# A change to a kernel

A Trainium2 kernel in Tile for eight cores. Each change is traced through the code before it is run; then its result is given, and at the end why.

## The inputs

From the reference program:

~~~python
kernel_name = 'mk_seq_preln_d1_jaxref_r8_7dae99'
_drawn_inputs = setup_float32
def setup_float32(seed: int=0):
    np.random.seed(seed)
    _w = jnp.asarray
    def _L0_attn_setup():
        import jax, jax.numpy as jnp
        import numpy as np
        import math
        DIM_EMB = 128
        DIM_QK = 128
        DIM_V = 128
        NORM_FACT = 1.0 / math.sqrt(DIM_EMB)
        key = jax.random.key(0)
        k0, k1, k2, k3 = jax.random.split(key, 4)
        x = jax.random.normal(k0, (4, 512, DIM_EMB), dtype=jnp.float32)
        s = 1.0 / math.sqrt(DIM_EMB)
        Wq = jax.random.uniform(k1, (DIM_QK, DIM_EMB), jnp.float32, -s, s)
        Wk = jax.random.uniform(k2, (DIM_QK, DIM_EMB), jnp.float32, -s, s)
        Wv = jax.random.uniform(k3, (DIM_V, DIM_EMB), jnp.float32, -s, s)
        return {'x': x, 'Wq': Wq, 'Wk': Wk, 'Wv': Wv}
    _L0_attn_in = _L0_attn_setup()
    def _L0_ffn_setup():
        import jax, jax.numpy as jnp
        import numpy as np
        B, S, D, E = (4, 256, 128, 8)
        H = 2 * D
        key = jax.random.key(0)
        ks = jax.random.split(key, 7)
        s_d = 1.0 / np.sqrt(D)
        s_h = 1.0 / np.sqrt(H)
        return {'x': jax.random.normal(ks[0], (B, S, D), dtype=jnp.float32), 'w_router': jax.random.normal(ks[1], (D, E), dtype=jnp.float32) * s_d, 'b_router': jnp.zeros((E,), dtype=jnp.float32), 'w1': jax.random.normal(ks[2], (E, D, H), dtype=jnp.float32) * s_d, 'b1': jnp.zeros((E, H), dtype=jnp.float32), 'w2': jax.random.normal(ks[3], (E, H, D), dtype=jnp.float32) * s_h, 'b2': jnp.zeros((E, D), dtype=jnp.float32)}
    _L0_ffn_in = _L0_ffn_setup()
    _d = {'L0_attn_x': _L0_attn_in['x'], 'L0_attn_Wq': _L0_attn_in['Wq'], 'L0_attn_Wk': _L0_attn_in['Wk'], 'L0_attn_Wv': _L0_attn_in['Wv'], 'L0_ffn_w_router': _L0_ffn_in['w_router'], 'L0_ffn_b_router': _L0_ffn_in['b_router'], 'L0_ffn_w1': _L0_ffn_in['w1'], 'L0_ffn_b1': _L0_ffn_in['b1'], 'L0_ffn_w2': _L0_ffn_in['w2'], 'L0_ffn_b2': _L0_ffn_in['b2']}
    _x0 = _d['L0_attn_x']
    _d['L0_attn_x'] = jax.random.normal(jax.random.fold_in(jax.random.key(0), 1), (4, 1024, 128), dtype=_x0.dtype)
    del _x0
    return _d
def setup_float32(seed=0):
    import zlib
    import numpy as np
    out = dict(_drawn_inputs(seed))
    spreads = {'L0_ffn_b_router': (0.0, 0.1), 'L0_ffn_b1': (0.0, 0.305), 'L0_ffn_b2': (0.0, 0.1)}
    factors = {}
    for name, (base, spread) in spreads.items():
        noise = np.random.default_rng([zlib.crc32(name.encode()), seed]).standard_normal(out[name].shape)
        drawn = base * np.exp(spread * noise) if base else spread * noise
        out[name] = jnp.asarray(drawn.astype(out[name].dtype))
    for name, factor in factors.items():
        out[name] = (out[name] * factor).astype(out[name].dtype)
    return out
def setup_inputs():
    return {k: jnp.asarray(v).astype(jnp.bfloat16) for k, v in setup_float32(0).items()}
~~~

## The kernel

This version passes the check below.

~~~python
import math
import concourse.bass as bass
from concourse import mybir
from concourse.kernels.custom_comms.operand import get_peer_info
from concourse.libnrt import PhysicalAddress, logical_to_physical_core_id
BF = mybir.dt.bfloat16
F32 = mybir.dt.float32
ACTF = mybir.ActivationFunctionType
ALU = mybir.AluOpType
AX = mybir.AxisListType
EPS = 1e-5
R128 = math.sqrt(128.0)
def input_shard_spec():
    return {"L0_attn_x": (("core_a", "core_b"), None, None)}
def kernel(tc, ins, outs):
    nc = tc.nc
    out = outs[0]
    x = ins["L0_attn_x"]
    with (
        tc.sbuf_pool(name="const", bufs=1) as cp,
        tc.sbuf_pool(name="work", bufs=1) as wp,
        tc.psum_pool(name="ps", bufs=1) as pp,
    ):
        def acc(name, dt=F32):
            return pp.tile([128, 512 if dt == F32 else 1024], dt, name=name, tag="acc", bufs=4)
        def big(name, dt=F32):
            return pp.tile([128, 1024], dt, name=name, tag="big", bufs=2)
        x_sb = wp.tile([128, 8, 128], BF, name="x_sb")
        xv = x[0].rearrange("(h g p j) d -> h p g (j d)", h=2, g=2, p=128, j=2)
        for h, eng in ((0, nc.sync), (1, nc.scalar)):
            eng.dma_start(
                out=x_sb[:, 4 * h : 4 * h + 4, :].rearrange("p (g j) d -> p g (j d)", g=2), in_=xv[h])
        nc.scalar.preload_act_table_set("natural_log_exp_and_others")
        pid_pe = nc.tensor.partition_id()
        half_pe = pid_pe % 2
        pid_v = nc.vector.partition_id()
        half_v = pid_v % 2
        wq = cp.tile([128, 128], BF, name="wq")
        wk = cp.tile([128, 128], BF, name="wk")
        wv = cp.tile([128, 128], BF, name="wv")
        nc.sync.dma_start(out=wq[:], in_=ins["L0_attn_Wq"][:, :])
        nc.sync.dma_start(out=wk[:], in_=ins["L0_attn_Wk"][:, :])
        nc.sync.dma_start(out=wv[:], in_=ins["L0_attn_Wv"][:, :])
        w1 = cp.tile([128, 8, 256], BF, name="w1")
        nc.sync.dma_start(out=w1[:], in_=ins["L0_ffn_w1"].rearrange("e d h -> d e h"))
        w2 = cp.tile([128, 8, 2, 128], BF, name="w2")
        nc.sync.dma_start(out=w2[:], in_=ins["L0_ffn_w2"].rearrange("e (p c) d -> p e c d", c=2))
        wr = cp.tile([128, 8], BF, name="wr")
        nc.sync.dma_start(out=wr[:], in_=ins["L0_ffn_w_router"][:, :])
        epsc = cp.tile([128, 1], F32, name="epsc")
        nc.gpsimd.memset(epsc[:], EPS)
        ident = cp.tile([128, 128], BF, name="ident")
        nc.gpsimd.memset(ident[:], 0.0)
        nc.gpsimd.affine_select(
            out=ident[:], in_=ident[:], compare_op=ALU.not_equal, fill=1.0, base=0,
            pattern=[[-1, 128]], channel_multiplier=1,
        )
        b2p = cp.tile([128, 128], BF, name="b2p")
        nc.gpsimd.memset(b2p[:], 0.0)
        b1n = cp.tile([8, 256], BF, name="b1n")
        nc.gpsimd.dma_start(out=b1n[:], in_=ins["L0_ffn_b1"][:, :])
        br = cp.tile([128, 8], BF, name="br")
        nc.gpsimd.dma_start(out=br[:], in_=ins["L0_ffn_b_router"][:].partition_broadcast(128))
        nc.gpsimd.dma_start(out=b2p[0:8, :], in_=ins["L0_ffn_b2"][:, :])
        evec = cp.tile([128, 128], BF, name="evec")
        nc.gpsimd.iota(evec[:], pattern=[[0, 128]], base=0, channel_multiplier=1,
                       allow_small_or_imprecise_dtypes=True)
        every = [wp.tile([128, 7, 256], BF, name=f"every{g}") for g in range(2)]
        for g in range(2):
            nc.gpsimd.memset(every[g][:].bitcast(F32) if False else every[g][:], 0.0)
        zz = cp.tile([128, 512], BF, name="zz")
        nc.vector.memset(zz[:], 0.0)
        def warm(n, name, src=None):
            d_ps = acc(name)
            r = zz[:] if src is None else src
            for _ in range(n):
                nc.tensor.matmul(d_ps[:, 0:512], lhsT=r[:, 0:128], rhs=r[:, 0:512], start=True, stop=True)
        warm(8, "warm0")
        a_ps = acc("a_ps")
        nc.tensor.matmul(a_ps[:, 0:128], lhsT=wq[:], rhs=wk[:], start=True, stop=True)
        a_sb = cp.tile([128, 128], BF, name="a_sb")
        nc.scalar.copy(a_sb[:], a_ps[:, 0:128])
        wvt_ps = acc("wvt_ps", BF)
        nc.tensor.transpose(wvt_ps[:, 0:128], wv[:], ident[:])
        wvt = cp.tile([128, 128], BF, name="wvt")
        nc.scalar.activation(wvt[:], wvt_ps[:, 0:128], ACTF.Copy, scale=1.0 / R128)
        st = wp.tile([128, 8, 3], F32, name="st")
        rs = wp.tile([128, 8], F32, name="rs")
        rl = wp.tile([128, 8], F32, name="rl")
        nm = wp.tile([128, 8], F32, name="nm")
        xh = wp.tile([128, 8, 128], BF, name="xh")
        xt_ps = acc("xt_ps", BF)
        xt = wp.tile([128, 1024], BF, name="xt")
        for h in range(2):
            hs = slice(4 * h, 4 * h + 4)
            for g in range(2 * h, 2 * h + 2):
                nc.vector.bn_stats(
                    out=st[:, 2 * g : 2 * g + 2, :].rearrange("p t s -> p (t s)"),
                    in_=x_sb[:, 2 * g : 2 * g + 2, :].rearrange("p t d -> p d t"),
                )
            nc.scalar.activation(rl[:, hs], st[:, hs, 2], ACTF.Ln, bias=epsc[:], scale=1.0 / 128.0)
            nc.scalar.activation(rs[:, hs], rl[:, hs], ACTF.Exp, scale=-0.5)
        for h in range(2):
            hs = slice(4 * h, 4 * h + 4)
            nc.vector.scalar_tensor_tensor(out=nm[:, hs], in0=st[:, hs, 1], scalar=-1.0, in1=rs[:, hs],
                                           op0=ALU.mult, op1=ALU.mult)
            for j in range(4 * h, 4 * h + 4):
                if j % 4 >= 2:
                    nc.scalar.activation(xh[:, j, :], x_sb[:, j, :], ACTF.Identity,
                                         bias=nm[:, j : j + 1], scale=rs[:, j : j + 1])
                else:
                    nc.vector.tensor_scalar(
                        out=xh[:, j, :], in0=x_sb[:, j, :], scalar1=st[:, j, 1:2],
                        scalar2=rs[:, j : j + 1], op0=ALU.subtract, op1=ALU.mult,
                    )
                nc.tensor.transpose(xt_ps[:, j * 128 : (j + 1) * 128], xh[:, j, :], ident[:])
        for h in range(2):
            nc.vector.tensor_copy(xt[:, 512 * h : 512 * h + 512], xt_ps[:, 512 * h : 512 * h + 512])
        b1_ps = acc("b1_ps", BF)
        for c in range(2):
            nc.tensor.transpose(
                b1_ps[:, c * 8 : c * 8 + 8],
                b1n[:].rearrange("e (p c) -> e c p", c=2)[:, c, :],
                ident[0:8, 0:8],
            )
        b1t = cp.tile([128, 2, 8], F32, name="b1t")
        g_ps = acc("g_ps")
        nc.tensor.matmul(g_ps[:], lhsT=a_sb[:], rhs=xt[:, bass.ds(half_pe * 512, 512)],
                         start=True, stop=True)
        gt = wp.tile([128, 512], BF, name="gt")
        nc.scalar.copy(gt[:, 0:256], g_ps[:, 0:256])
        nc.vector.tensor_copy(gt[:, 256:512], g_ps[:, 256:512])
        va = wp.tile([128, 8, 129], BF, name="va")
        nc.gpsimd.memset(va[:, :, 128:129], 1.0)
        for h in range(2):
            v_ps = acc(f"v_ps{h}")
            for j in range(4):
                k = 4 * h + j
                nc.tensor.matmul(v_ps[:, j * 128 : (j + 1) * 128], lhsT=xt[:, k * 128 : (k + 1) * 128], rhs=wvt[:],
                                 start=True, stop=True)
            nc.vector.tensor_copy(va[:, 4 * h : 4 * h + 4, 0:128],
                                  v_ps[:].rearrange("p (a b) -> p a b", a=4))
        nc.vector.tensor_copy(b1t[:], b1_ps[:, 0:16].rearrange("p (c e) -> p c e", c=2))
        h1 = wp.tile([128, 4, 128], F32, name="h1")
        rc = wp.tile([128, 4], F32, name="rc")
        xown = wp.tile([128, 4, 128], BF, name="xown")
        nc.vector.tensor_copy(xown[:], x_sb[:, bass.ds(half_v * 4, 4), :])
        st2 = wp.tile([128, 4, 3], F32, name="st2")
        rs2 = wp.tile([128, 4], F32, name="rs2")
        rl2 = wp.tile([128, 4], F32, name="rl2")
        x2 = wp.tile([128, 4, 128], BF, name="x2")
        x2t = wp.tile([128, 512], BF, name="x2t")
        pt = wp.tile([128, 2, 8, 256], BF, name="pt")
        for q in range(2):
            for kk in range(2):
                lt_ps = big(f"lt_ps{q}{kk}")
                for k4 in range(4):
                    k = kk * 4 + k4
                    nc.tensor.matmul(lt_ps[:, k4 * 256 : (k4 + 1) * 256], lhsT=xt[:, k * 128 : (k + 1) * 128],
                                     rhs=gt[:, q * 256 : (q + 1) * 256], start=True, stop=True)
                nc.scalar.activation(pt[:, q, 4 * kk : 4 * kk + 4, :].rearrange("p a b -> p (a b)"), lt_ps[:],
                                     ACTF.Exp)
            for i in range(2):
                t = 2 * q + i
                o_ps = acc(f"o_ps{t}")
                for k in range(8):
                    nc.tensor.matmul(o_ps[:, 0:129], lhsT=pt[:, q, k, i * 128 : (i + 1) * 128], rhs=va[:, k, :],
                                     start=(k == 0), stop=(k == 7))
                nc.vector.reciprocal(rc[:, t : t + 1], o_ps[:, 128:129])
                nc.vector.scalar_tensor_tensor(
                    out=h1[:, t, :], in0=o_ps[:, 0:128], scalar=rc[:, t : t + 1], in1=xown[:, t, :],
                    op0=ALU.mult, op1=ALU.add)
            qs = slice(2 * q, 2 * q + 2)
            nc.vector.bn_stats(
                out=st2[:, qs, :].rearrange("p t s -> p (t s)"),
                in_=h1[:, qs, :].rearrange("p t d -> p d t"),
            )
            nc.scalar.activation(rl2[:, qs], st2[:, qs, 2], ACTF.Ln, bias=epsc[:], scale=1.0 / 128.0)
            nc.scalar.activation(rs2[:, qs], rl2[:, qs], ACTF.Exp, scale=-0.5)
            x2t_ps = acc(f"x2t_ps{q}", BF)
            for t in range(2 * q, 2 * q + 2):
                nc.vector.tensor_scalar(
                    out=x2[:, t, :], in0=h1[:, t, :], scalar1=st2[:, t, 1:2],
                    scalar2=rs2[:, t : t + 1], op0=ALU.subtract, op1=ALU.mult)
                nc.tensor.transpose(x2t_ps[:, (t - 2 * q) * 128 : (t - 2 * q + 1) * 128], x2[:, t, :], ident[:])
            nc.vector.tensor_copy(x2t[:, 256 * q : 256 * q + 256], x2t_ps[:, 0:256])
        r_ps = acc("r_ps")
        for t in range(4):
            nc.tensor.matmul(r_ps[:, t * 8 : t * 8 + 8], lhsT=x2t[:, t * 128 : (t + 1) * 128], rhs=wr[:],
                             start=True, stop=True)
        lg = wp.tile([128, 4, 8], F32, name="lg")
        nc.vector.tensor_tensor(out=lg[:], in0=r_ps[:, 0:32].rearrange("p (a b) -> p a b", a=4),
                                in1=br[:].unsqueeze(1).to_broadcast([128, 4, 8]), op=ALU.add)
        lmx = wp.tile([128, 4], F32, name="lmx")
        nc.vector.tensor_reduce(out=lmx[:], in_=lg[:], axis=AX.X, op=ALU.max)
        oh = wp.tile([128, 4, 128], BF, name="oh")
        nc.gpsimd.memset(oh[:], 0.0)
        dl = wp.tile([128, 4, 8], F32, name="dl")
        nc.vector.tensor_tensor(out=dl[:], in0=lg[:], in1=lmx[:].unsqueeze(2).to_broadcast([128, 4, 8]),
                                op=ALU.subtract)
        nc.vector.tensor_scalar(out=oh[:, :, 0:8], in0=dl[:], scalar1=0.0, scalar2=None, op0=ALU.is_equal)
        ex = wp.tile([128, 4, 8], F32, name="ex")
        nc.scalar.activation(ex[:], dl[:], ACTF.Exp)
        pr = wp.tile([128, 4], F32, name="pr")
        prs = wp.tile([128, 4], F32, name="prs")
        oht_ps = acc("oht_ps", BF)
        for t in range(4):
            nc.tensor.transpose(oht_ps[:, t * 128 : (t + 1) * 128], oh[:, t, :], ident[:])
        oht = wp.tile([128, 512], BF, name="oht")
        nc.vector.tensor_copy(oht[:], oht_ps[:, 0:512])
        ix_ps = acc("ix_ps")
        nc.tensor.matmul(ix_ps[:], lhsT=evec[:], rhs=oht[:], start=True, stop=True)
        ixb = wp.tile([128, 512], BF, name="ixb")
        nc.vector.tensor_copy(ixb[:], ix_ps[:])
        hm = wp.tile([128, 16, 512], BF, name="hm")
        for e in range(8):
            mk = wp.tile([128, 512], BF, name=f"mk{e}", tag="mk", bufs=4)
            nc.vector.tensor_scalar(out=mk[:], in0=ixb[:], scalar1=float(e), scalar2=None, op0=ALU.is_equal)
            for c in range(2):
                n = 2 * e + c
                h_ps = acc(f"h_ps{n}")
                nc.tensor.matmul(h_ps[:], lhsT=w1[:].rearrange("p e (h c) -> p e c h", c=2)[:, e, c, :],
                                 rhs=x2t[:], start=True, stop=True)
                hr = wp.tile([128, 512], BF, name=f"hr{n}", tag="hr", bufs=8)
                if n % 5 == 4:
                    nc.vector.tensor_scalar(out=hr[:], in0=h_ps[:], scalar1=b1t[:, c, e : e + 1], scalar2=0.0,
                                            op0=ALU.add, op1=ALU.max)
                else:
                    nc.scalar.activation(hr[:], h_ps[:], ACTF.Relu, bias=b1t[:, c, e : e + 1])
                nc.vector.tensor_tensor(out=hm[:, n, :], in0=hr[:], in1=mk[:], op=ALU.mult)
        nc.vector.tensor_reduce(out=prs[:], in_=ex[:], axis=AX.X, op=ALU.add)
        nc.vector.reciprocal(pr[:], prs[:])
        fin = [wp.tile([128, 256], BF, name=f"fin{g}") for g in range(2)]
        y_ps = [big(f"y_ps{q}") for q in range(2)]
        for t in range(4):
            yj = y_ps[t // 2][:, (t % 2) * 512 : (t % 2) * 512 + 128]
            nc.tensor.matmul(yj, lhsT=oht[:, t * 128 : (t + 1) * 128], rhs=b2p[:], start=True, stop=False)
            for n in range(16):
                nc.tensor.matmul(yj, lhsT=hm[:, n, t * 128 : (t + 1) * 128], rhs=w2[:, n // 2, n % 2, :],
                                 start=False, stop=(n == 15))
            nc.vector.scalar_tensor_tensor(
                out=fin[t // 2][:, (t % 2) * 128 : (t % 2) * 128 + 128], in0=yj, scalar=pr[:, t : t + 1],
                in1=h1[:, t, :], op0=ALU.mult, op1=ALU.add)
        ov = out.rearrange("b s d -> (b s d)").rearrange("(r g p f) -> g p r f", r=8, g=2, p=128)
        with tc.collective(replica_groups=[list(range(8))], shared_outs=[e[:] for e in every], sems=2) as cc:
            for arm in tc.SwitchCoreId([mybir.EngineType.Pool], n=128):
                rank = arm.logical % 8
                base = arm.logical - rank
                pas = [PhysicalAddress.from_phys(logical_to_physical_core_id(base + r, arm.node_id_4),
                                                 node_id=arm.node_id_4) for r in range(8)]
                for g in range(2):
                    if rank:
                        peer = get_peer_info(pas[rank], pas[0])
                        cc.remote_dma(every[g][:, rank - 1, :], fin[g][:], remote_sem=cc.sems[g],
                                      pid=peer.peer_pid, routing_id=peer.peer_routing_id, dma_engine_mask=peer.peer_dma_mask)
                    else:
                        if g == 0:
                            cc.wait_entry_barrier(synchronizes=[e[:] for e in every])
                        inc = sum(bin(get_peer_info(pas[r], pas[0]).peer_dma_mask).count("1")
                                  for r in range(1, 8))
                        cc.wait_inc(cc.sems[g], inc, acquire=[every[g][:]])
        for g in range(2):
            nc.sync.dma_start(out=ov[g][:, 0, :], in_=fin[g][:])
            nc.sync.dma_start(out=ov[g][:, 1:8, :], in_=every[g][:])
~~~

## The check

Each version is built for the chip and then run in the instruction-level simulator with its race detector on. The run must end, and the outputs must be finite and agree with the reference within bounds. A version can fail by a data race, a semaphore race, a deadlock, NaN or inf, wrong values, a read of memory that it has not written, or a refusal by the build. The simulator fills memory that was never written with NaN and refuses most reads of bytes that still belong to an earlier tile. Tile gives a tile its slot at its first write; tiles of one tag take their slots in the order in which the code first writes them, while other ready work may be reordered; a deadlock over slots is found when the kernel is built.

## Change 1, to the kernel above

~~~diff
--- before.py
+++ after.py
@@ -9,6 +9,11 @@
 ALU = mybir.AluOpType
 AX = mybir.AxisListType
 EPS = 1e-5
+BIG = 1e30
+I32 = mybir.dt.int32
+NP = 2
+ON_DVE = {(0, 3, 1), (0, 6, 1), (1, 2, 1), (1, 3, 1), (1, 4, 1), (1, 5, 1), (1, 6, 1)}
+ENG = (mybir.EngineType.PE, mybir.EngineType.Activation, mybir.EngineType.DVE)
 R128 = math.sqrt(128.0)
 def input_shard_spec():
     return {"L0_attn_x": (("core_a", "core_b"), None, None)}
@@ -31,10 +36,8 @@
             eng.dma_start(
                 out=x_sb[:, 4 * h : 4 * h + 4, :].rearrange("p (g j) d -> p g (j d)", g=2), in_=xv[h])
         nc.scalar.preload_act_table_set("natural_log_exp_and_others")
-        pid_pe = nc.tensor.partition_id()
-        half_pe = pid_pe % 2
-        pid_v = nc.vector.partition_id()
-        half_v = pid_v % 2
+        half_pe = nc.tensor.partition_id() % 2
+        half_g = nc.gpsimd.partition_id() % 2
         wq = cp.tile([128, 128], BF, name="wq")
         wk = cp.tile([128, 128], BF, name="wk")
         wv = cp.tile([128, 128], BF, name="wv")
@@ -42,11 +45,15 @@
         nc.sync.dma_start(out=wk[:], in_=ins["L0_attn_Wk"][:, :])
         nc.sync.dma_start(out=wv[:], in_=ins["L0_attn_Wv"][:, :])
         w1 = cp.tile([128, 8, 256], BF, name="w1")
+        w2 = cp.tile([128, 8, 2, 128], BF, name="w2")
+        wr = cp.tile([128, 8], BF, name="wr")
+        nc.sync.dma_start(out=w2[:], in_=ins["L0_ffn_w2"].rearrange("e (p c) d -> p e c d", c=2))
         nc.sync.dma_start(out=w1[:], in_=ins["L0_ffn_w1"].rearrange("e d h -> d e h"))
-        w2 = cp.tile([128, 8, 2, 128], BF, name="w2")
-        nc.sync.dma_start(out=w2[:], in_=ins["L0_ffn_w2"].rearrange("e (p c) d -> p e c d", c=2))
-        wr = cp.tile([128, 8], BF, name="wr")
         nc.sync.dma_start(out=wr[:], in_=ins["L0_ffn_w_router"][:, :])
+        zz = cp.tile([128, 512], BF, name="zz")
+        nc.vector.memset(zz[:], 0.0)
+        ones = cp.tile([128, 128], BF, name="ones")
+        nc.vector.memset(ones[:], 1.0)
         epsc = cp.tile([128, 1], F32, name="epsc")
         nc.gpsimd.memset(epsc[:], EPS)
         ident = cp.tile([128, 128], BF, name="ident")
@@ -55,41 +62,17 @@
             out=ident[:], in_=ident[:], compare_op=ALU.not_equal, fill=1.0, base=0,
             pattern=[[-1, 128]], channel_multiplier=1,
         )
-        b2p = cp.tile([128, 128], BF, name="b2p")
-        nc.gpsimd.memset(b2p[:], 0.0)
-        b1n = cp.tile([8, 256], BF, name="b1n")
-        nc.gpsimd.dma_start(out=b1n[:], in_=ins["L0_ffn_b1"][:, :])
-        br = cp.tile([128, 8], BF, name="br")
-        nc.gpsimd.dma_start(out=br[:], in_=ins["L0_ffn_b_router"][:].partition_broadcast(128))
-        nc.gpsimd.dma_start(out=b2p[0:8, :], in_=ins["L0_ffn_b2"][:, :])
-        evec = cp.tile([128, 128], BF, name="evec")
-        nc.gpsimd.iota(evec[:], pattern=[[0, 128]], base=0, channel_multiplier=1,
-                       allow_small_or_imprecise_dtypes=True)
-        every = [wp.tile([128, 7, 256], BF, name=f"every{g}") for g in range(2)]
-        for g in range(2):
-            nc.gpsimd.memset(every[g][:].bitcast(F32) if False else every[g][:], 0.0)
-        zz = cp.tile([128, 512], BF, name="zz")
-        nc.vector.memset(zz[:], 0.0)
-        def warm(n, name, src=None):
+        def warm(n, name):
             d_ps = acc(name)
-            r = zz[:] if src is None else src
             for _ in range(n):
-                nc.tensor.matmul(d_ps[:, 0:512], lhsT=r[:, 0:128], rhs=r[:, 0:512], start=True, stop=True)
+                nc.tensor.matmul(d_ps[:, 0:512], lhsT=zz[:, 0:128], rhs=zz[:], start=True, stop=True)
         warm(8, "warm0")
-        a_ps = acc("a_ps")
-        nc.tensor.matmul(a_ps[:, 0:128], lhsT=wq[:], rhs=wk[:], start=True, stop=True)
-        a_sb = cp.tile([128, 128], BF, name="a_sb")
-        nc.scalar.copy(a_sb[:], a_ps[:, 0:128])
-        wvt_ps = acc("wvt_ps", BF)
-        nc.tensor.transpose(wvt_ps[:, 0:128], wv[:], ident[:])
-        wvt = cp.tile([128, 128], BF, name="wvt")
-        nc.scalar.activation(wvt[:], wvt_ps[:, 0:128], ACTF.Copy, scale=1.0 / R128)
         st = wp.tile([128, 8, 3], F32, name="st")
         rs = wp.tile([128, 8], F32, name="rs")
         rl = wp.tile([128, 8], F32, name="rl")
         nm = wp.tile([128, 8], F32, name="nm")
         xh = wp.tile([128, 8, 128], BF, name="xh")
-        xt_ps = acc("xt_ps", BF)
+        xt_ps = [acc(f"xt_ps{h}", BF) for h in range(2)]
         xt = wp.tile([128, 1024], BF, name="xt")
         for h in range(2):
             hs = slice(4 * h, 4 * h + 4)
@@ -104,64 +87,158 @@
             hs = slice(4 * h, 4 * h + 4)
             nc.vector.scalar_tensor_tensor(out=nm[:, hs], in0=st[:, hs, 1], scalar=-1.0, in1=rs[:, hs],
                                            op0=ALU.mult, op1=ALU.mult)
-            for j in range(4 * h, 4 * h + 4):
-                if j % 4 >= 2:
+            for j, eng in ((4 * h + 3, "p"), (4 * h + 2, "a"), (4 * h, "v"), (4 * h + 1, "v")):
+                if eng == "a":
                     nc.scalar.activation(xh[:, j, :], x_sb[:, j, :], ACTF.Identity,
                                          bias=nm[:, j : j + 1], scale=rs[:, j : j + 1])
                 else:
-                    nc.vector.tensor_scalar(
+                    (nc.vector if eng == "v" else nc.gpsimd).tensor_scalar(
                         out=xh[:, j, :], in0=x_sb[:, j, :], scalar1=st[:, j, 1:2],
                         scalar2=rs[:, j : j + 1], op0=ALU.subtract, op1=ALU.mult,
                     )
-                nc.tensor.transpose(xt_ps[:, j * 128 : (j + 1) * 128], xh[:, j, :], ident[:])
-        for h in range(2):
-            nc.vector.tensor_copy(xt[:, 512 * h : 512 * h + 512], xt_ps[:, 512 * h : 512 * h + 512])
-        b1_ps = acc("b1_ps", BF)
-        for c in range(2):
-            nc.tensor.transpose(
-                b1_ps[:, c * 8 : c * 8 + 8],
-                b1n[:].rearrange("e (p c) -> e c p", c=2)[:, c, :],
-                ident[0:8, 0:8],
-            )
-        b1t = cp.tile([128, 2, 8], F32, name="b1t")
-        g_ps = acc("g_ps")
-        nc.tensor.matmul(g_ps[:], lhsT=a_sb[:], rhs=xt[:, bass.ds(half_pe * 512, 512)],
-                         start=True, stop=True)
+            for j in range(4 * h, 4 * h + 4):
+                nc.tensor.transpose(xt_ps[h][:, (j % 4) * 128 : (j % 4 + 1) * 128], xh[:, j, :], ident[:])
+            if h:
+                nc.scalar.copy(xt[:, 512:1024], xt_ps[1][:, 0:512])
+            else:
+                nc.vector.tensor_copy(xt[:, 0:512], xt_ps[0][:, 0:512])
+        a_ps = acc("a_ps")
+        nc.tensor.matmul(a_ps[:, 0:128], lhsT=wq[:], rhs=wk[:], start=True, stop=True)
+        a_sb = cp.tile([128, 128], BF, name="a_sb")
+        nc.scalar.copy(a_sb[:], a_ps[:, 0:128])
+        wvt_ps = acc("wvt_ps", BF)
+        nc.tensor.transpose(wvt_ps[:, 0:128], wv[:], ident[:])
+        wvt = cp.tile([128, 128], BF, name="wvt")
+        nc.scalar.activation(wvt[:], wvt_ps[:, 0:128], ACTF.Copy, scale=1.0 / R128)
         gt = wp.tile([128, 512], BF, name="gt")
-        nc.scalar.copy(gt[:, 0:256], g_ps[:, 0:256])
-        nc.vector.tensor_copy(gt[:, 256:512], g_ps[:, 256:512])
+        for q, cpy in ((0, nc.scalar.copy), (1, nc.vector.tensor_copy)):
+            g_ps = acc(f"g_ps{q}")
+            nc.tensor.matmul(g_ps[:, 0:256], lhsT=a_sb[:], rhs=xt[:, bass.ds(half_pe * 512 + q * 256, 256)],
+                             start=True, stop=True)
+            cpy(gt[:, 256 * q : 256 * q + 256], g_ps[:, 0:256])
         va = wp.tile([128, 8, 129], BF, name="va")
         nc.gpsimd.memset(va[:, :, 128:129], 1.0)
-        for h in range(2):
-            v_ps = acc(f"v_ps{h}")
-            for j in range(4):
-                k = 4 * h + j
-                nc.tensor.matmul(v_ps[:, j * 128 : (j + 1) * 128], lhsT=xt[:, k * 128 : (k + 1) * 128], rhs=wvt[:],
-                                 start=True, stop=True)
-            nc.vector.tensor_copy(va[:, 4 * h : 4 * h + 4, 0:128],
-                                  v_ps[:].rearrange("p (a b) -> p a b", a=4))
-        nc.vector.tensor_copy(b1t[:], b1_ps[:, 0:16].rearrange("p (c e) -> p c e", c=2))
+        def values():
+            for h in range(2):
+                v_ps = acc(f"v_ps{h}")
+                for j in range(4):
+                    k = 4 * h + j
+                    nc.tensor.matmul(v_ps[:, j * 128 : (j + 1) * 128], lhsT=xt[:, k * 128 : (k + 1) * 128],
+                                     rhs=wvt[:], start=True, stop=True)
+                nc.vector.tensor_copy(va[:, 4 * h : 4 * h + 4, 0:128],
+                                      v_ps[:].rearrange("p (a b) -> p a b", a=4))
+        b1n = cp.tile([8, 256], BF, name="b1n")
+        nc.gpsimd.dma_start(out=b1n[:], in_=ins["L0_ffn_b1"][:, :])
+        b2p = cp.tile([128, 128], BF, name="b2p")
+        nc.gpsimd.memset(b2p[:], 0.0)
+        nc.gpsimd.dma_start(out=b2p[0:8, :], in_=ins["L0_ffn_b2"][:, :])
+        brp = cp.tile([128, 8], BF, name="brp")
+        nc.gpsimd.memset(brp[:], 0.0)
+        nc.gpsimd.dma_start(out=brp[0:1, :], in_=ins["L0_ffn_b_router"][:].unsqueeze(0))
+        xown = wp.tile([128, 4, 128], BF, name="xown")
+        nc.gpsimd.tensor_copy(xown[:], x_sb[:, bass.ds(half_g * 4, 4), :])
+        rev = cp.tile([128, 2, 8], F32, name="rev")
+        nc.gpsimd.iota(rev[:], pattern=[[0, 2], [-1, 8]], base=8, channel_multiplier=0,
+                       allow_small_or_imprecise_dtypes=True)
+        pv = cp.tile([128, 1], F32, name="pv")
+        nc.gpsimd.memset(pv[:], -1.0)
+        for r0 in (0, 32):
+            nc.gpsimd.iota(pv[r0 : r0 + 8, :], pattern=[[0, 1]], base=8, channel_multiplier=-1,
+                           allow_small_or_imprecise_dtypes=True)
+        sel = cp.tile([128, 128], BF, name="sel")
+        nc.gpsimd.memset(sel[:], 0.0)
+        for r0 in (0, 32):
+            nc.gpsimd.tensor_copy(sel[0:8, r0 : r0 + 8], ident[0:8, 0:8])
+        noth = cp.tile([128, 8, 8], BF, name="noth")
+        nc.gpsimd.memset(noth[:], -1.0)
+        nc.gpsimd.affine_select(out=noth[:], in_=noth[:], compare_op=ALU.not_equal, fill=0.0, base=0,
+                                pattern=[[1, 8], [-1, 8]], channel_multiplier=0)
+        eye = cp.tile([8, 8], F32, name="eye")
+        nc.gpsimd.tensor_copy(eye[:], ident[0:8, 0:8])
+        neg = cp.tile([8, 8], F32, name="neg")
+        nc.gpsimd.tensor_scalar(out=neg[:], in0=eye[:], scalar1=-1.0, scalar2=BIG, op0=ALU.add, op1=ALU.mult)
+        pen = cp.tile([128, NP, 2, 128], BF, name="pen")
+        nc.gpsimd.memset(pen[:], 0.0)
+        for e in range(NP):
+            nc.gpsimd.tensor_scalar(
+                out=pen[0:8, e, :, :], in0=b1n[:].rearrange("e (p c) -> e c p", c=2),
+                scalar1=eye[:, e : e + 1], scalar2=neg[:, e : e + 1], op0=ALU.mult, op1=ALU.add)
+        radj = cp.tile([128, 8, 2, 128], BF, name="radj")
+        nc.gpsimd.memset(radj[:], 0.0)
+        b1t = cp.tile([128, 2, 8], F32, name="b1t")
+        tab = cp.tile([128, 128], BF, name="tab")
+        def bias_tables():
+            b1_ps = acc("b1_ps", BF)
+            for c in range(2):
+                nc.tensor.transpose(
+                    b1_ps[:, c * 8 : c * 8 + 8],
+                    b1n[:].rearrange("e (p c) -> e c p", c=2)[:, c, :],
+                    ident[0:8, 0:8],
+                )
+            nc.vector.tensor_copy(b1t[:], b1_ps[:, 0:16].rearrange("p (c e) -> p c e", c=2))
+            rb1 = cp.tile([128, 8, 2], BF, name="rb1")
+            nc.gpsimd.tensor_scalar(out=rb1[:].rearrange("p e c -> p c e"), in0=b1t[:], scalar1=0.0, scalar2=None,
+                                    op0=ALU.max)
+            for r0 in (0, 32):
+                nc.gpsimd.tensor_tensor(
+                    out=radj[:, NP:8, :, r0 : r0 + 8],
+                    in0=rb1[:, NP:8, :].unsqueeze(3).to_broadcast([128, 8 - NP, 2, 8]),
+                    in1=noth[:, NP:8, :].unsqueeze(2).to_broadcast([128, 8 - NP, 2, 8]), op=ALU.mult)
+            t_ps = acc("t_ps")
+            nc.tensor.matmul(t_ps[:, 0:128], lhsT=sel[:], rhs=b2p[:], start=True, stop=False)
+            for e in range(NP, 8):
+                for c in range(2):
+                    nc.tensor.matmul(t_ps[:, 0:128], lhsT=radj[:, e, c, :], rhs=w2[:, e, c, :],
+                                     start=False, stop=(e == 7 and c == 1))
+            nc.vector.tensor_copy(tab[:], t_ps[:, 0:128])
+            nc.vector.tensor_tensor(out=tab[32:40, :], in0=t_ps[32:40, 0:128], in1=tab[32:40, :], op=ALU.subtract)
         h1 = wp.tile([128, 4, 128], F32, name="h1")
         rc = wp.tile([128, 4], F32, name="rc")
-        xown = wp.tile([128, 4, 128], BF, name="xown")
-        nc.vector.tensor_copy(xown[:], x_sb[:, bass.ds(half_v * 4, 4), :])
         st2 = wp.tile([128, 4, 3], F32, name="st2")
         rs2 = wp.tile([128, 4], F32, name="rs2")
         rl2 = wp.tile([128, 4], F32, name="rl2")
         x2 = wp.tile([128, 4, 128], BF, name="x2")
         x2t = wp.tile([128, 512], BF, name="x2t")
         pt = wp.tile([128, 2, 8, 256], BF, name="pt")
-        for q in range(2):
+        lmx = wp.tile([128, 4], F32, name="lmx")
+        dl = wp.tile([128, 4, 8], F32, name="dl")
+        sl = wp.tile([128, 4, 8], F32, name="sl")
+        ixc = wp.tile([128, 4], BF, name="ixc")
+        ex = wp.tile([128, 4, 8], F32, name="ex")
+        pr = wp.tile([128, 4], F32, name="pr")
+        prs = wp.tile([128, 4], F32, name="prs")
+        oht = wp.tile([128, 512], BF, name="oht")
+        x2m = wp.tile([128, 2, 8, 256], BF, name="x2m")
+        hm = wp.tile([128, 2, 8, 2, 256], BF, name="hm")
+        fin = [wp.tile([128, 256], BF, name=f"fin{g}") for g in range(2)]
+        every = [wp.tile([128, 7, 256], BF, name=f"every{g}") for g in range(2)]
+        dg = wp.tile([128, 4, 128], BF, name="dg")
+        mx = wp.tile([128, 4], F32, name="mx")
+        def true_max():
+            for t in range(4):
+                l_ps = big(f"l_ps{t}")
+                for kk in range(2):
+                    nc.tensor.matmul(l_ps[:, kk * 512 : kk * 512 + 512], lhsT=gt[:, t * 128 : (t + 1) * 128],
+                                     rhs=xt[:, kk * 512 : kk * 512 + 512], start=True, stop=True)
+                nc.vector.tensor_reduce(out=mx[:, t : t + 1], in_=l_ps[:], axis=AX.X, op=ALU.max, negate=True)
+                nc.vector.tensor_scalar(out=dg[:, t, :], in0=ident[:], scalar1=mx[:, t : t + 1], scalar2=None,
+                                        op0=ALU.mult)
+        def logits(q, tm):
             for kk in range(2):
                 lt_ps = big(f"lt_ps{q}{kk}")
                 for k4 in range(4):
                     k = kk * 4 + k4
-                    nc.tensor.matmul(lt_ps[:, k4 * 256 : (k4 + 1) * 256], lhsT=xt[:, k * 128 : (k + 1) * 128],
-                                     rhs=gt[:, q * 256 : (q + 1) * 256], start=True, stop=True)
+                    reg = lt_ps[:, k4 * 256 : (k4 + 1) * 256]
+                    nc.tensor.matmul(reg, lhsT=xt[:, k * 128 : (k + 1) * 128],
+                                     rhs=gt[:, q * 256 : (q + 1) * 256], start=True, stop=not tm)
+                    if tm:
+                        nc.tensor.matmul(reg, lhsT=ones[:], rhs=dg[:, 2 * q : 2 * q + 2, :].rearrange("p a b -> p (a b)"),
+                                         start=False, stop=True)
                 nc.scalar.activation(pt[:, q, 4 * kk : 4 * kk + 4, :].rearrange("p a b -> p (a b)"), lt_ps[:],
                                      ACTF.Exp)
-            for i in range(2):
-                t = 2 * q + i
+        def mix(q):
+            for t in range(2 * q, 2 * q + 2):
+                i = t % 2
                 o_ps = acc(f"o_ps{t}")
                 for k in range(8):
                     nc.tensor.matmul(o_ps[:, 0:129], lhsT=pt[:, q, k, i * 128 : (i + 1) * 128], rhs=va[:, k, :],
@@ -170,6 +247,7 @@
                 nc.vector.scalar_tensor_tensor(
                     out=h1[:, t, :], in0=o_ps[:, 0:128], scalar=rc[:, t : t + 1], in1=xown[:, t, :],
                     op0=ALU.mult, op1=ALU.add)
+        def norm2(q):
             qs = slice(2 * q, 2 * q + 2)
             nc.vector.bn_stats(
                 out=st2[:, qs, :].rearrange("p t s -> p (t s)"),
@@ -184,63 +262,127 @@
                     scalar2=rs2[:, t : t + 1], op0=ALU.subtract, op1=ALU.mult)
                 nc.tensor.transpose(x2t_ps[:, (t - 2 * q) * 128 : (t - 2 * q + 1) * 128], x2[:, t, :], ident[:])
             nc.vector.tensor_copy(x2t[:, 256 * q : 256 * q + 256], x2t_ps[:, 0:256])
-        r_ps = acc("r_ps")
-        for t in range(4):
-            nc.tensor.matmul(r_ps[:, t * 8 : t * 8 + 8], lhsT=x2t[:, t * 128 : (t + 1) * 128], rhs=wr[:],
-                             start=True, stop=True)
-        lg = wp.tile([128, 4, 8], F32, name="lg")
-        nc.vector.tensor_tensor(out=lg[:], in0=r_ps[:, 0:32].rearrange("p (a b) -> p a b", a=4),
-                                in1=br[:].unsqueeze(1).to_broadcast([128, 4, 8]), op=ALU.add)
-        lmx = wp.tile([128, 4], F32, name="lmx")
-        nc.vector.tensor_reduce(out=lmx[:], in_=lg[:], axis=AX.X, op=ALU.max)
-        oh = wp.tile([128, 4, 128], BF, name="oh")
-        nc.gpsimd.memset(oh[:], 0.0)
-        dl = wp.tile([128, 4, 8], F32, name="dl")
-        nc.vector.tensor_tensor(out=dl[:], in0=lg[:], in1=lmx[:].unsqueeze(2).to_broadcast([128, 4, 8]),
-                                op=ALU.subtract)
-        nc.vector.tensor_scalar(out=oh[:, :, 0:8], in0=dl[:], scalar1=0.0, scalar2=None, op0=ALU.is_equal)
-        ex = wp.tile([128, 4, 8], F32, name="ex")
-        nc.scalar.activation(ex[:], dl[:], ACTF.Exp)
-        pr = wp.tile([128, 4], F32, name="pr")
-        prs = wp.tile([128, 4], F32, name="prs")
-        oht_ps = acc("oht_ps", BF)
-        for t in range(4):
-            nc.tensor.transpose(oht_ps[:, t * 128 : (t + 1) * 128], oh[:, t, :], ident[:])
-        oht = wp.tile([128, 512], BF, name="oht")
-        nc.vector.tensor_copy(oht[:], oht_ps[:, 0:512])
-        ix_ps = acc("ix_ps")
-        nc.tensor.matmul(ix_ps[:], lhsT=evec[:], rhs=oht[:], start=True, stop=True)
-        ixb = wp.tile([128, 512], BF, name="ixb")
-        nc.vector.tensor_copy(ixb[:], ix_ps[:])
-        hm = wp.tile([128, 16, 512], BF, name="hm")
-        for e in range(8):
-            mk = wp.tile([128, 512], BF, name=f"mk{e}", tag="mk", bufs=4)
-            nc.vector.tensor_scalar(out=mk[:], in0=ixb[:], scalar1=float(e), scalar2=None, op0=ALU.is_equal)
+        ixp = {}
+        def router(q):
+            qs = slice(2 * q, 2 * q + 2)
+            r_ps = acc(f"r_ps{q}")
+            for t in range(2):
+                rr = r_ps[:, t * 8 : t * 8 + 8]
+                nc.tensor.matmul(rr, lhsT=x2t[:, q * 256 + t * 128 : q * 256 + (t + 1) * 128], rhs=wr[:],
+                                 start=True, stop=False)
+                nc.tensor.matmul(rr, lhsT=ones[:], rhs=brp[:], start=False, stop=True)
+            lg = r_ps[:, 0:16].rearrange("p (a b) -> p a b", a=2)
+            nc.vector.tensor_reduce(out=lmx[:, qs], in_=lg, axis=AX.X, op=ALU.max)
+            nc.vector.tensor_tensor(out=dl[:, qs, :], in0=lg, in1=lmx[:, qs].unsqueeze(2).to_broadcast([128, 2, 8]),
+                                    op=ALU.subtract)
+            nc.vector.scalar_tensor_tensor(out=sl[:, qs, :], in0=dl[:, qs, :], scalar=0.0, in1=rev[:],
+                                           op0=ALU.is_equal, op1=ALU.mult)
+            nc.vector.tensor_reduce(out=ixc[:, qs], in_=sl[:, qs, :], axis=AX.X, op=ALU.max)
+            ix_ps = acc(f"ix_ps{q}")
+            for t in range(2):
+                nc.tensor.matmul(ix_ps[:, t * 128 : (t + 1) * 128],
+                                 lhsT=ixc[:, 2 * q + t : 2 * q + t + 1].to_broadcast([128, 128]), rhs=ident[:],
+                                 start=True, stop=True)
+            nc.vector.tensor_scalar(out=oht[:, q * 256 : q * 256 + 256], in0=ix_ps[:, 0:256], scalar1=pv[:],
+                                    scalar2=None, op0=ALU.is_equal)
+            nc.scalar.activation(ex[:, qs, :], dl[:, qs, :], ACTF.Exp)
+            ixp[q] = ix_ps
+        def prob(q):
+            qs = slice(2 * q, 2 * q + 2)
+            nc.vector.tensor_reduce(out=prs[:, qs], in_=ex[:, qs, :], axis=AX.X, op=ALU.add)
+            nc.vector.reciprocal(pr[:, qs], prs[:, qs])
+        def masked(q, e):
+            if e >= NP:
+                nc.vector.scalar_tensor_tensor(
+                    out=x2m[:, q, e, :], in0=ixp[q][:, 0:256], scalar=float(8 - e),
+                    in1=x2t[:, 256 * q : 256 * q + 256], op0=ALU.is_equal, op1=ALU.mult)
+        def layer1(q, e):
+            h_ps = acc(f"h_ps{q}{e}")
+            w1e = w1[:].rearrange("p e (h c) -> p e c h", c=2)
             for c in range(2):
-                n = 2 * e + c
-                h_ps = acc(f"h_ps{n}")
-                nc.tensor.matmul(h_ps[:], lhsT=w1[:].rearrange("p e (h c) -> p e c h", c=2)[:, e, c, :],
-                                 rhs=x2t[:], start=True, stop=True)
-                hr = wp.tile([128, 512], BF, name=f"hr{n}", tag="hr", bufs=8)
-                if n % 5 == 4:
-                    nc.vector.tensor_scalar(out=hr[:], in0=h_ps[:], scalar1=b1t[:, c, e : e + 1], scalar2=0.0,
+                hc = h_ps[:, c * 256 : c * 256 + 256]
+                if e < NP:
+                    nc.tensor.matmul(hc, lhsT=w1e[:, e, c, :], rhs=x2t[:, 256 * q : 256 * q + 256],
+                                     start=True, stop=False)
+                    nc.tensor.matmul(hc, lhsT=pen[:, e, c, :], rhs=oht[:, 256 * q : 256 * q + 256],
+                                     start=False, stop=True)
+                else:
+                    nc.tensor.matmul(hc, lhsT=w1e[:, e, c, :], rhs=x2m[:, q, e, :], start=True, stop=True)
+            if e < NP:
+                nc.scalar.activation(hm[:, q, e, :, :].rearrange("p c n -> p (c n)"), h_ps[:], ACTF.Relu)
+                return
+            for c in range(2):
+                hc = h_ps[:, c * 256 : c * 256 + 256]
+                if (q, e, c) in ON_DVE:
+                    nc.vector.tensor_scalar(out=hm[:, q, e, c, :], in0=hc, scalar1=b1t[:, c, e : e + 1], scalar2=0.0,
                                             op0=ALU.add, op1=ALU.max)
                 else:
-                    nc.scalar.activation(hr[:], h_ps[:], ACTF.Relu, bias=b1t[:, c, e : e + 1])
-                nc.vector.tensor_tensor(out=hm[:, n, :], in0=hr[:], in1=mk[:], op=ALU.mult)
-        nc.vector.tensor_reduce(out=prs[:], in_=ex[:], axis=AX.X, op=ALU.add)
-        nc.vector.reciprocal(pr[:], prs[:])
-        fin = [wp.tile([128, 256], BF, name=f"fin{g}") for g in range(2)]
-        y_ps = [big(f"y_ps{q}") for q in range(2)]
-        for t in range(4):
-            yj = y_ps[t // 2][:, (t % 2) * 512 : (t % 2) * 512 + 128]
-            nc.tensor.matmul(yj, lhsT=oht[:, t * 128 : (t + 1) * 128], rhs=b2p[:], start=True, stop=False)
-            for n in range(16):
-                nc.tensor.matmul(yj, lhsT=hm[:, n, t * 128 : (t + 1) * 128], rhs=w2[:, n // 2, n % 2, :],
-                                 start=False, stop=(n == 15))
-            nc.vector.scalar_tensor_tensor(
-                out=fin[t // 2][:, (t % 2) * 128 : (t % 2) * 128 + 128], in0=yj, scalar=pr[:, t : t + 1],
-                in1=h1[:, t, :], op0=ALU.mult, op1=ALU.add)
+                    nc.scalar.activation(hm[:, q, e, c, :], hc, ACTF.Relu, bias=b1t[:, c, e : e + 1])
+        yp = {}
+        def layer2(q, e):
+            if e == 0:
+                yp[q] = big(f"y_ps{q}")
+            for t in range(2):
+                yt = yp[q][:, t * 512 : t * 512 + 128]
+                if e == 0:
+                    nc.tensor.matmul(yt, lhsT=oht[:, q * 256 + t * 128 : q * 256 + (t + 1) * 128], rhs=tab[:],
+                                     start=True, stop=False)
+                for c in range(2):
+                    nc.tensor.matmul(yt, lhsT=hm[:, q, e, c, t * 128 : (t + 1) * 128], rhs=w2[:, e, c, :],
+                                     start=False, stop=(e == 7 and c == 1))
+        def finish(q):
+            for t in range(2):
+                nc.vector.scalar_tensor_tensor(
+                    out=fin[q][:, t * 128 : t * 128 + 128], in0=yp[q][:, t * 512 : t * 512 + 128],
+                    scalar=pr[:, 2 * q + t : 2 * q + t + 1], in1=h1[:, 2 * q + t, :], op0=ALU.mult, op1=ALU.add)
+        units = [(q, e) for q in range(2) for e in range(8)]
+        LAG = 2
+        def main(tm):
+            if tm:
+                true_max()
+            logits(0, tm)
+            if not tm:
+                values()
+            logits(1, tm)
+            mix(0)
+            norm2(0)
+            router(0)
+            mix(1)
+            if not tm:
+                bias_tables()
+                check()
+            norm2(1)
+            router(1)
+            for q in range(2):
+                prob(q)
+            for i in range(8 + LAG):
+                masked(*units[i])
+                layer1(*units[i])
+                if i >= LAG:
+                    layer2(*units[i - LAG])
+            finish(0)
+        flag = wp.tile([128, 1], I32, name="flag")
+        def check():
+            ge = wp.tile([128, 4], F32, name="ge")
+            ok = wp.tile([128, 4], BF, name="ok")
+            nc.vector.tensor_scalar(out=ge[:], in0=rc[:], scalar1=1e-30, scalar2=None, op0=ALU.is_ge)
+            nc.vector.scalar_tensor_tensor(out=ok[:], in0=rc[:], scalar=1e25, in1=ge[:], op0=ALU.is_le, op1=ALU.mult)
+            c_ps = acc("c_ps")
+            nc.tensor.matmul(c_ps[:, 0:4], lhsT=ones[:], rhs=ok[:], start=True, stop=True)
+            with nc.allow_low_precision("integers up to 512"):
+                nc.vector.tensor_reduce(out=flag[:], in_=c_ps[:, 0:4], axis=AX.X, op=ALU.add)
+        main(False)
+        good = nc.values_load(flag[0:1, 0:1], engines=ENG, min_val=0, max_val=512)
+        with tc.If(good < 512):
+            main(True)
+        for i in range(8 + LAG, 16 + LAG):
+            if i < 16:
+                masked(*units[i])
+                layer1(*units[i])
+            layer2(*units[i - LAG])
+        finish(1)
+        for g in range(2):
+            nc.gpsimd.memset(every[g][:], 0.0)
         ov = out.rearrange("b s d -> (b s d)").rearrange("(r g p f) -> g p r f", r=8, g=2, p=128)
         with tc.collective(replica_groups=[list(range(8))], shared_outs=[e[:] for e in every], sems=2) as cc:
             for arm in tc.SwitchCoreId([mybir.EngineType.Pool], n=128):
~~~

### Trace

1. The hunks in order.
 - Constants: `BIG`, `NP = 2`, `ON_DVE`, `ENG`.
 - Partition ids: `half_v` becomes `half_g` on GpSimd.
 - Loads: `w2` before `w1`; `zz` earlier; new `ones`. The early `b2p`, `b1n`, `br`, `evec` and `every` setup leaves its place.
 - Layer norm: `xt_ps` becomes two `acc` tiles; one column in four moves to GpSimd.
 - `a_sb` and `wvt` move after the transposes; `g_ps` splits in two.
 - New bias tables: `rev`, `pv`, `sel`, `noth`, `eye`, `neg`, `pen`, `radj`, `tab`.
 - Attention, norm, router and experts become functions over q; `ixp` and `yp` are dictionaries of PSUM tiles.
 - `main(False)`, a flag, `tc.If(good < 512)` around `main(True)`, then the rest of q = 1. The `every` memset moves just before the collective.

2. PSUM space and operands. `acc` has 4 slots of one bank and `big` 2 slots of two banks: 4 + 4 = 8 banks, as before. The GpSimd instructions name only SBUF tiles (`x_sb`, `b1n`, `b1t`, `ident`, `rb1`, `noth`), so the PSUM ban is met. On VectorE, `lg` with `lmx`, `ixp[q]` with `x2t`, and `t_ps[32:40]` with `tab[32:40]` each have one PSUM tensor input. VectorE writes into PSUM: none.

3. Are the new tables written before use? `pv` is filled with -1, then rows 0..7 and 32..39 get 8..1. `ixc` holds 8 minus the first winning expert, so `oht` has ones in row e and row 32+e. `tab` rows 0..7 hold the rounded table and rows 32..39 the residual; the other rows are zero, since `sel` and `radj` are zeroed there. `brp` is zeroed, then row 0 is loaded, and a matmul by `ones` adds that row to every token. All written first.

4. Is the masking arithmetic right? For e = 0, 1, `pen` row e carries b1 and the other seven rows carry -1e30; Relu makes non-members zero. For e = 2..7, a non-member column of `x2m` is zero, so `hm` is relu(b1). `noth[e, f]` is -1 for e != f and 0 at e = f, so row f of the table subtracts relu(b1) through w2 for every other expert of 2..7. The sums agree.

5. Does each PSUM group stay intact? `logits` with `tm=False` closes each 256-column region with one start/stop matmul. `layer1` for e < NP finishes the pair at columns 0..255 before opening 256..511 of the bank. `r_ps` likewise finishes t = 0 before t = 1; a later start clears bits, not data. `y_ps` puts t = 0 and t = 1 at columns 0 and 512, different banks. Intact.

6. What value does the flag take? `rc` is the reciprocal of a sum of 1024 exponentials. Normalised x with weights uniform in ±0.088 gives a q element variance near 128 × 0.0026 = 0.33, and a logit spread near sqrt(128 × 0.11) = 3.8. Logits near 20 give sums far below 1e30. Every `ok` is 1, the `ones` matmul gives 128 in each of four columns, and the reduce gives 512. `good < 512` is false: the body of the If is built but not executed.

7. Which values cross the If? `main` runs units 0..9: (0,0)..(0,7), (1,0), (1,1). With LAG 2, `layer2` covers units 0..7, all q = 0. After it come `masked(1,2)`..`masked(1,7)`, the rest of `layer1`, and all of `layer2(1, ·)`. `yp[1]` is created at i = 10, after the If, so it is safe. `hm[:, 1, 0:2]`, `oht`, `x2t`, `pr` and `h1` are single SBUF tiles written by `main(False)`; also safe.

8. What about `ixp[1]`? `router` ends with `ixp[q] = ix_ps`, and `ix_ps = acc(f"ix_ps{q}")` is a new tile at each call. The Python body of `with tc.If(good < 512): main(True)` is traced regardless of the runtime value. So after tracing, `ixp[1]` names the tile created inside the If. `masked(1,0)` and `masked(1,1)` do nothing, since `if e >= NP` fails. The first `masked` read for q = 1 is `masked(1,2)` at i = 10, after the If: `in0=ixp[q][:, 0:256]`, the If's tile. Its only writers are the two `ix_ps` matmuls in the skipped body. Nothing has written those bytes under that name.

9. Could the slot still hold the first `ix_ps1` by luck? That tile's last reader is the `oht` comparison in `router(1)` of `main(False)`, so it is then released. Afterwards `main(False)` first-writes ten `h_ps` tiles, `h_ps00`..`h_ps11`, in the same 4-slot tag. Counting in plain rotation from the first `ix_ps1`: ten `h_ps`, then in the If `o_ps0`, `o_ps1`, `x2t_ps0`, `r_ps0`, `ix_ps0`, `o_ps2`, `o_ps3`, `x2t_ps1`, `r_ps1`, `ix_ps1`. That is 20 later, the same slot modulo 4, but `h_ps03` and `h_ps07` (4 and 8 later) have written it in between. With allocation from free slots, ten `h_ps` over four slots reuse the released slot as well. So the bytes belong to an earlier tile, probably an `h_ps`.

10. Would a read that went through give the right result? `ixp[1]` would be compared for equality with 6..1 against hidden pre-activations. Matches would be rare, `x2m[:, 1, 2:8]` would be near zero, and q = 1 tokens routed to experts 2..7 would lose the part of their expert output that comes from `x2t`. The values would be finite but wrong, so the refused read comes first.

11. Could the slots deadlock earlier? In the If, `ix_ps1` is held past the If until `masked(1,7)`, while ten `h_ps` need slots. Tile takes slots from a free pool, so three remain once `masked(0,2)`..`masked(0,7)` have read `ix_ps0`, and each `h_ps` is released by its Relu. Strict rotation would instead make the If's `h_ps03` wait on a read after the If; that remains a lesser possibility. In `main(False)`, `ix_ps0` is held only until `masked(0,7)`, which needs no new `acc` tile, so reordering can free it.

12. Remaining places. The If body uses only PE, ACT and DVE, matching `ENG`. The `flag` reduce into int32 sits under `allow_low_precision`. The `every` memset still precedes the collective and its entry barrier. The new SBUF tiles `x2m` (8 KiB) and `hm` (16 KiB, the old size) are small.

13. Weighing. The sure fault is step 8: after a skipped If, `masked(1,2)` reads a PSUM tile written only inside it, whose slot holds another tile's data. The forecast is a refused read; wrong values follow if it were let through, and a slot deadlock at build is the smaller alternative.

Verdict before the run: it reads memory that it has not written, or goes out of bounds (chance of passing: 6 in 100).

### Result

The version failed with a data race.

~~~text
concourse.bass_interp.WorkerRaceCondition: Worker process crashed during simulation: 1 (exit code 1), 2 (exit code 1), 3 (exit code 1), 4 (exit code 1), 5 (exit code 1), 6 (exit code 1), 7 (exit code 1), 8 (exit code 1)
Worker 1 raised bass_rust.PsumBankConflict: PSUM bank conflict (core 0): DVE READ(ix_ps1_672) and the earlier Activation READ(h_ps10_492) both use PSUM bank 2, partitions 0-31, and nothing orders them: the earlier instruction is Activation instruction #34 and engine DVE is only synchronized with Activation instructions through #33. Two engines may not access one 2048-byte PSUM bank within the same 32-partition quadrant at the same time, reads included and whether or not their bytes overlap (here partitions 0-127 on Activation and 0-127 on DVE): the bank is one single-ported RAM per partition a [cut]
Prior Instruction I-497 : ACT Activation wait:S[PE_88]>=158 out=[dt.bfloat16@hm_248_set+4096:[[8192, 128], [1, 512]]] in=[dt.float32@h_ps10_492_set:[[512, 128], [1, 512]], 0, 1, 0] func=ActivationFunctionType.Relu  update:S[Activation_88]++1 layer=timed_kernel
Current Instruction I-778 : DVE TensorScalarPtr wait:S[PE_88]>=259 out=[dt.bfloat16@x2m_247_set+2560:[[4096, 128], [1, 256]]] in=[dt.float32@ix_ps1_672_set:[[512, 128], [1, 256]], 6, dt.bfloat16@x2t_237_set+256:[[512, 128], [1, 256]]] op0=AluOpType.is_equal reverse0=False op1=AluOpType.mult reverse1=False apply_transpose=False is_tensor_scalar_addr=False is_scalar_tensor_tensor=True is_tensor_tensor_scan=False negate_second_output=False  update:S[DVE_88]++1 layer=timed_kernel
Prior Instruction Traceback:
File "kernel.py", line 374, in kernel
~~~

## Trying a fix

Step 8 found it: after the If, `masked(1,2)` reads `ixp[1]`, the skipped body's `ix_ps1_672`. Its PE wait (259) does not order DVE behind Activation #34's read of `h_ps10_492` in bank 2. The repair needs the index in storage that both paths write.

~~~diff
--- before.py
+++ after.py
@@ -263,5 +263,5 @@
                 nc.tensor.transpose(x2t_ps[:, (t - 2 * q) * 128 : (t - 2 * q + 1) * 128], x2[:, t, :], ident[:])
             nc.vector.tensor_copy(x2t[:, 256 * q : 256 * q + 256], x2t_ps[:, 0:256])
-        ixp = {}
+        ixs = wp.tile([128, 2, 256], BF, name="ixs")
         def router(q):
             qs = slice(2 * q, 2 * q + 2)
@@ -287,5 +287,5 @@
                                     scalar2=None, op0=ALU.is_equal)
             nc.scalar.activation(ex[:, qs, :], dl[:, qs, :], ACTF.Exp)
-            ixp[q] = ix_ps
+            nc.vector.tensor_copy(ixs[:, q, :], ix_ps[:, 0:256])
         def prob(q):
             qs = slice(2 * q, 2 * q + 2)
@@ -295,5 +295,5 @@
             if e >= NP:
                 nc.vector.scalar_tensor_tensor(
-                    out=x2m[:, q, e, :], in0=ixp[q][:, 0:256], scalar=float(8 - e),
+                    out=x2m[:, q, e, :], in0=ixs[:, q, :], scalar=float(8 - e),
                     in1=x2t[:, 256 * q : 256 * q + 256], op0=ALU.is_equal, op1=ALU.mult)
         def layer1(q, e):
~~~

Both calls of `main` write the single SBUF tile `ixs`; a skipped If leaves the first result, an executed one replaces it. Integers 1 to 8 are exact in bf16, and the tile takes 1 KiB per partition. No PSUM tile is then read across the If. The remaining risk is slot reuse: the first `h_ps` after the skipped body must still be ordered behind Activation's read of `h_ps10`, which the first fault may have hidden. Chance of passing: 77 in 100.

The patched version passed the check.

The run confirms that the bank conflict is gone and the outputs agree; the patched version was not run on a chip. The patch cures the fault: `masked` now reads `ixs`, which `main(False)` also writes. In `masked` it gives up reading `ix_ps` directly, for one VectorE copy per `router` call, and keeps the rest of the change. With the flag at 512, `main(True)` was not executed, so the run tests only the skipped path.

## Why change 1 failed

The rule comes from the message and the Trainium skill's PSUM page: two engines on one bank and quadrant at once collide, reads included. The branch was skipped: in the If's `norm2`, DVE reads `rs2`, which ACT writes there after that Relu, so had the body run, DVE would have been synchronised past it. The If's matmuls and DVE accesses that would have ordered the bank therefore did not run.

Before the change there was no If, and the masks read `ixb`, an SBUF copy of `ix_ps`.

Harm on a chip follows without timing luck: the skipped branch leaves `ixp[1]` with other data, so the masks are wrong. An actual collision also corrupts reads.

The trace in hindsight. The cause was reached in steps 7 and 8; step 13 misnamed how it is met: "The forecast is a refused read". The end of step 10, "so the refused read comes first", makes the same mistake. The run stopped at the bank check, so it does not show whether the read itself would have been refused. Step 9 had already named the last owner as "probably an `h_ps`", whose q = 1 readers before the If are Relus on ACT. Asking which wait orders DVE after that Relu would have shown a PSUM bank pair, since the waits around the slot's reuse belong to the skipped branch.

Step 9's plain rotation did not give the slot's last owner: it put `h_ps03` and `h_ps07` there, while the message shows `h_ps10`. Step 11's deadlock did not occur: the build went through. Step 10's wrong values are sound for the failing version, but the run did not get that far. The patched version has no such read, and step 11's longer slot hold is gone too, since no PSUM tile is kept in `ixp`.

To carry over. When a change traces the same Python function again under `tc.If`, check each Python name it rebinds to a pool tile and reads after the If. For a PSUM tile, ask also which engine last used that bank when the branch is skipped, and what orders the later read after it.
